# A change to a kernel

A Trainium2 kernel in raw Bass. Each change is traced through the code before it is run; then its result is given, and at the end why.

## The kernel

This version passes the check below.

~~~python
from contextlib import ExitStack
from functools import partial
import concourse.bass as bass
from concourse import mybir
ALU = mybir.AluOpType
ACT = mybir.ActivationFunctionType
F32 = mybir.dt.float32
BF16 = mybir.dt.bfloat16
I32 = mybir.dt.int32
P = 128
TABLES = 5
QUAD = 4
LOAD_TILES = 10
EDGE_SLOTS = 4
SUM_SLOTS = 4
NODE_P = 125
WIDE_P = 112
TAIL_WINDOWS = 7
X_WINDOWS = 10
GROUP = 32
EPS = 1e-5
def gnn_kernel(nc, x, src, dst, edge, cent, vor, z_in, z_out, w_cent, b_cent, w_vor, b_vor, w_sum, b_sum,
               tables, out):
    N, D = x.shape
    E, F = edge.shape
    DEG = z_in.shape[0]
    KZ = DEG // P
    FULL = E // P
    REST = E - FULL * P
    NT = FULL + (REST > 0)
    NQ = -(-NT // QUAD)
    NW = N // NODE_P
    ROWS = tables[0].shape[0]
    assert N == NW * NODE_P and NODE_P <= P and NW <= P and ROWS == NW * P >= N + P and F == P
    assert REST > 0 and FULL % LOAD_TILES == 0 and DEG % P == 0
    assert NW % X_WINDOWS == 0
    NTP = NQ * QUAD
    NLOAD = FULL // LOAD_TILES
    ZERO_COPIES = 8
    ZERO_COLS = NW * F // ZERO_COPIES
    tail_sizes = [2]
    while sum(tail_sizes) < NW:
        left = NW - sum(tail_sizes)
        tail_sizes.append(min(TAIL_WINDOWS, left - 2) if left > 2 else left)
    tail_start = [sum(tail_sizes[:c]) for c in range(len(tail_sizes) + 1)]
    NTAIL = len(tail_sizes)
    table_of = [0] * 4 + [0, 1] * 4 + [0, 1, 2] * 4 + [0, 1, 2, 3] * 4
    table_of += [i % TABLES for i in range(NT - len(table_of))]
    turn = [table_of[:i].count(t) for i, t in enumerate(table_of)]
    def tiles(q):
        return range(min(QUAD, NT - q * QUAD))
    side = [[] for _ in range(NQ)]
    HIST_SLOTS = 1 + NQ // 2
    side[0].append(("keys", 1))
    for h in range(NQ):
        side[1 + h // 2].append(("hist", h))
    for w in range(NW):
        side[HIST_SLOTS - NW + w].append(("stats", w))
    side[HIST_SLOTS].append(("degrees", 0))
    for w in range(NW + 1):
        side[HIST_SLOTS + 1 + 2 * w].append(("node", w))
    assert not side[NQ - 1]
    with ExitStack() as ctx:
        def sb(name, shape, dt=F32):
            return ctx.enter_context(nc.sbuf_tensor(name, shape, dt))
        def sem(name):
            return ctx.enter_context(nc.semaphore(name))
        base = sb("base", [P, NW, D])
        edge_ring = sb("edge_ring", [P, EDGE_SLOTS * LOAD_TILES * F])
        edge_last = sb("edge_last", [P, F])
        summed = sb("summed", [P, SUM_SLOTS, QUAD * F])
        same = sb("same", [P, 2, QUAD * P])
        index_area = sb("index_area", [P, 4 * NTP])
        src_i = index_area[:, 0:NT].bitcast(I32)
        key_f = index_area[:, NTP:2 * NTP]
        halves = index_area[:, 2 * NTP:4 * NTP].bitcast(BF16).rearrange("p (k t) -> p k t", k=4)
        scratch = sb("scratch", [P, 5 * 512])
        dst_i = scratch[:, 0:NT].bitcast(I32)
        z_f = scratch[:, 0:2 * KZ * D]
        pre = scratch[:, 0:1024].rearrange("p (b n) -> p b n", b=2)
        gate = scratch[:, 1024:2048].rearrange("p (b n) -> p b n", b=2)
        normed = scratch[:, 2048:2560].rearrange("p (b n) -> p b n", b=2)
        z_parts = sb("z_parts", [P, 3, 2 * KZ * D], BF16)
        zeros = z_parts[:, :, :].rearrange("p a b -> p (a b)").bitcast(F32)[:, 0:ZERO_COLS]
        hot_hi = sb("hot_hi", [P, 2, P, 2, QUAD], BF16)
        hot_lo = sb("hot_lo", [P, 2, NW, 2, QUAD], BF16)
        z_hot = sb("z_hot", [P, 2, 2, KZ, NODE_P], BF16)
        ident = sb("ident", [P, P])
        ident_b = sb("ident_b", [P, P], BF16)
        weigh_bits = sb("weigh_bits", [P, P // GROUP], I32)
        look_bits = sb("look_bits", [P, P // GROUP], I32)
        weigh, look = weigh_bits[:, :].bitcast(F32), look_bits[:, :].bitcast(F32)
        seen = sb("seen", [P, 2, QUAD, P // GROUP])
        iota_hi = sb("iota_hi", [P, P, 2, QUAD], BF16)
        iota_lo = sb("iota_lo", [P, NW, 2, QUAD], BF16)
        dummy_i = sb("dummy_i", [P, 1], I32)
        dummy = sb("dummy_row", [P, 1])
        bins = sb("bins", [P, KZ])
        earlier = sb("earlier", [P, 2, QUAD])
        divert = sb("divert", [P, 2, QUAD])
        vec_cols = sb("vec_cols", [P, 2, NW])
        rows_b = sb("rows_b", [P, 5, D])
        w_sb = sb("w_sb", [P, D])
        stats = sb("stats", [P, 2, 6])
        meanvar = sb("meanvar", [P, NW, 2])
        rstd = sb("rstd", [P, 3, NW])
        shift = sb("shift", [P, NW])
        outdeg = sb("outdeg", [P, NW])
        degc = sb("degc", [P, 2, NW])
        pair = scratch[:, 0:4 * F].rearrange("p (b n) -> p b n", b=2)
        sumT = scratch[:, 4 * F:6 * F].rearrange("p (b n) -> p b n", b=2)
        tail = [edge_ring[:, 0:TAIL_WINDOWS * TABLES * F], index_area[:, 0:TAIL_WINDOWS * TABLES * F]]
        tail = [t.rearrange("p (w t f) -> p w t f", t=TABLES, f=F) for t in tail]
        bank = [ctx.enter_context(nc.psum_tensor(f"bank{i}", [P, 512], F32)) for i in range(8)]
        ps_src = bank[0:2]
        ps_sum = bank[2:4]
        ps_out_count, ps_in_count = bank[4][:, 0:NW], bank[5][:, 0:NW]
        ps_deg = [bank[6], bank[4]]
        ps_z = [bank[7], bank[5]]
        ps_seen = [b[:, 0:QUAD * (P // GROUP)].rearrange("p (t g) -> p t g", t=QUAD) for b in ps_src]
        ps_sumT = bank[0:2]
        ps_y = bank[2:4]
        s_idx_in = [sem("s_src_in"), sem("s_dst_in")]
        s_const_in = sem("s_const_in")
        s_z_in = sem("s_z_in")
        s_zeroed = [sem(f"s_zeroed{i}") for i in range(2)]
        s_edge = [sem(f"s_edge{i}") for i in range(EDGE_SLOTS)]
        s_edge_last = sem("s_edge_last")
        s_x = [sem(f"s_x{i}") for i in range(NW // X_WINDOWS)]
        s_scatter = [sem(f"s_scatter{t}") for t in range(TABLES)]
        s_tail = [sem(f"s_tail{i}") for i in range(2)]
        s_out = sem("s_out")
        s_made = sem("s_made")
        s_fill = sem("s_fill")
        s_cleared = sem("s_cleared")
        s_keys = sem("s_keys")
        s_chain = sem("s_chain")
        s_srow = sem("s_srow")
        s_same = sem("s_same")
        s_seen = sem("s_seen")
        s_rows = sem("s_rows")
        s_comb = sem("s_comb")
        s_evac = sem("s_evac")
        s_hot = sem("s_hot")
        s_count = sem("s_count")
        s_mean = sem("s_mean")
        s_var = sem("s_var")
        s_root = sem("s_root")
        s_deg = sem("s_deg")
        s_degrow = sem("s_degrow")
        s_zhot = sem("s_zhot")
        s_z = sem("s_z")
        s_pre = sem("s_pre")
        s_norm = sem("s_norm")
        s_gate = sem("s_gate")
        s_node = sem("s_node")
        s_pair = sem("s_pair")
        s_sumT = sem("s_sumT")
        s_sumT_sb = sem("s_sumT_sb")
        s_y = sem("s_y")
        s_fin = sem("s_fin")
        def load_of(w):
            return max(c for c in range(NTAIL) if tail_start[c] <= w)
        def edges_of(g):
            s = g % EDGE_SLOTS
            n = LOAD_TILES * F
            return edge_ring[:, s * n:(s + 1) * n], edge[0:FULL * P, :].rearrange(
                "(p t) f -> p (t f)", p=P)[:, g * n:(g + 1) * n]
        def by_partition(ap):
            return ap.rearrange("(p w) d -> p w d", w=NW)
        def store(act, c):
            w0, w1 = tail_start[c:c + 2]
            act.wait_ge(s_fin, w1)
            for p0, p1 in ((0, WIDE_P), (WIDE_P, NODE_P)):
                act.dma_start(by_partition(out)[p0:p1, w0:w1, :], base[p0:p1, w0:w1, :]).then_inc(s_out, 16)
        block = ctx.enter_context(nc.Block())
        @block.sync
        def _(sp):
            sp.dma_start(src_i[:, 0:FULL], src[0:FULL * P].rearrange("(p t) -> p t", p=P)).then_inc(s_idx_in[0], 16)
            def load(g):
                a, b = edges_of(g)
                sp.dma_start(a, b).then_inc(s_edge[g % EDGE_SLOTS], 16)
            def feed(g):
                if g >= EDGE_SLOTS:
                    sp.wait_ge(s_comb, ((g - EDGE_SLOTS + 1) * LOAD_TILES - 1) // QUAD + 1)
                load(g)
            load(0)
            sp.wait_ge(s_cleared, 1)
            pieces = [(t, a) for t in range(TABLES) for a in range(ZERO_COPIES)]
            for n, (t, a) in enumerate(pieces):
                if n >= 2:
                    sp.wait_ge(s_zeroed[n % 2], 16 * (n // 2))
                table = tables[t].rearrange("r f -> (r f)").rearrange("(p a c) -> p a c", p=P, a=ZERO_COPIES)
                sp.dma_start(table[:, a, :], zeros).then_inc(s_zeroed[n % 2], 16)
                if n == 1:
                    sp.dma_start(dst_i[:, 0:FULL], dst[0:FULL * P].rearrange("(p t) -> p t", p=P)).then_inc(s_idx_in[1], 16)
                if a == ZERO_COPIES - 1:
                    feed(t + 1)
            def constants():
                sp.wait_ge(s_cleared, 4)
                sp.dma_start(edge_last[0:REST, :], edge[FULL * P:E, :]).then_inc(s_edge_last, 16)
                for k, v in enumerate((cent, vor)):
                    sp.dma_start(vec_cols[0:NODE_P, k, :], v.rearrange("(p w) o -> p (w o)", w=NW)).then_inc(s_const_in, 16)
                for k, v in enumerate((w_cent, w_vor, b_cent, b_vor, b_sum)):
                    row = v if k < 2 else v.rearrange("(o d) -> o d", o=1)
                    sp.dma_start(rows_b[:, k, :], row[0].partition_broadcast(P)).then_inc(s_const_in, 16)
                sp.dma_start(w_sb[:, :], w_sum).then_inc(s_const_in, 16)
            def z_tables():
                sp.wait_ge(s_keys, 2)
                for k, z in enumerate((z_in, z_out)):
                    sp.dma_start(z_f[:, k * KZ * D:(k + 1) * KZ * D].rearrange("p (c d) -> p c d", c=KZ),
                                 z.rearrange("(c p) d -> p c d", p=P)).then_inc(s_z_in, 16)
            def x_windows(i):
                sp.wait_ge(s_keys, 2)
                w0, w1 = i * X_WINDOWS, (i + 1) * X_WINDOWS
                for p0, p1 in ((0, WIDE_P), (WIDE_P, NODE_P)):
                    sp.dma_start(base[p0:p1, w0:w1, :], by_partition(x)[p0:p1, w0:w1, :]).then_inc(s_x[i], 16)
            later = [z_tables, constants] + [partial(x_windows, i) for i in range(len(s_x))]
            for g in range(TABLES + 1, NLOAD):
                feed(g)
                if g % 4 == 0 and later:
                    later.pop(0)()
            sp.wait_ge(s_comb, NQ)
            sp.wait_ge(s_rows, NQ)
            sp.wait_ge(s_count, NQ)
            for t in range(TABLES):
                sp.wait_ge(s_scatter[t], 16 * table_of.count(t))
            for c in range(NTAIL):
                w0, w1 = tail_start[c:c + 2]
                if c >= 2:
                    sp.wait_ge(s_sumT, tail_start[c - 1])
                for t in range(TABLES):
                    sp.dma_start(tail[c % 2][:, 0:w1 - w0, t, :], by_partition(tables[t])[:, w0:w1, :]).then_inc(s_tail[c % 2], 16)
            sp.wait_ge(s_out, 16 * 2 * NTAIL)
        @block.gpsimd
        def _(pool):
            g = nc.gpsimd
            g.iota(dummy_i[:, :], pattern=[[0, 1]], base=N, channel_multiplier=1).then_inc(s_made, 1)
            g.memset(ident[:, :], 0.0).then_inc(s_fill, 1)
            g.memset(weigh_bits[:, :], 0).then_inc(s_fill, 1)
            g.memset(look_bits[:, :], 0).then_inc(s_fill, 1)
            pool.wait_ge(s_fill, 3)
            fills = 3
            for a in range(P // GROUP):
                r = slice(a * GROUP, (a + 1) * GROUP)
                for bits, step in ((weigh_bits, -2), (look_bits, 2)):
                    g.iota(bits[r, a:a + 1], pattern=[[0, 1]], base=127 << 23,
                           channel_multiplier=step << 23).then_inc(s_fill, 1)
                    fills += 1
                    pool.wait_ge(s_fill, fills)
            g.affine_select(out=ident[:, :], in_=ident[:, :], compare_op=ALU.not_equal, fill=1.0, base=0,
                            pattern=[[-1, P]], channel_multiplier=1).then_inc(s_made, 1)
            g.iota(iota_hi[:, :, :, :], pattern=[[P, P], [0, 2 * QUAD]], base=0, channel_multiplier=0,
                   allow_small_or_imprecise_dtypes=True).then_inc(s_made, 1)
            g.iota(iota_lo[:, :, :, :], pattern=[[1, NW], [0, 2 * QUAD]], base=0, channel_multiplier=0,
                   allow_small_or_imprecise_dtypes=True).then_inc(s_made, 1)
            g.iota(bins[:, :], pattern=[[P, KZ]], base=0, channel_multiplier=1,
                   allow_small_or_imprecise_dtypes=True).then_inc(s_made, 1)
            for q in range(NQ):
                pool.wait_ge(s_rows, q + 1)
                pool.wait_ge(s_evac, q + 1)
                for i in range(len(tiles(q))):
                    c = q * QUAD + i
                    t = table_of[c]
                    if turn[c] == 0:
                        for half in s_zeroed:
                            pool.wait_ge(half, 16 * (t + 1) * ZERO_COPIES // 2)
                    else:
                        pool.wait_ge(s_scatter[t], 16 * turn[c])
                    g.indirect_dma_start(tables[t][:, :], bass.IndirectOffsetOnAxis(src_i[:, c:c + 1], 0),
                                         summed[:, q % SUM_SLOTS, i * F:(i + 1) * F], None,
                                         compute_op=ALU.add).then_inc(s_scatter[t], 16)
        @block.vector
        def _(dve):
            v = nc.vector
            chained = [0]
            def link(ins):
                chained[0] += 1
                ins.then_inc(s_chain, 1)
                dve.wait_ge(s_chain, chained[0])
            v.memset(zeros, 0.0).then_inc(s_cleared, 1)
            dve.wait_ge(s_made, 1)
            v.tensor_copy(src_i[:, FULL:NT], dummy_i[:, :]).then_inc(s_cleared, 1)
            v.tensor_copy(dst_i[:, FULL:NT], dummy_i[:, :]).then_inc(s_cleared, 1)
            v.memset(edge_last[:, :], 0.0).then_inc(s_cleared, 1)
            v.tensor_copy(dummy[:, :], dummy_i[:, :])
            dve.wait_ge(s_made, 5)
            v.tensor_copy(ident_b[:, :], ident[:, :])
            for a in range(1, P // GROUP):
                link(v.memset(look[a * GROUP:(a + 1) * GROUP, 0:a], 4.0 ** GROUP))
            work = base[:, 0:4 * (NTP // D + 1), :].rearrange("p a b -> p (a b)")
            work_i, quot, rest, over = (work[:, k * NTP:k * NTP + NT] for k in range(4))
            work_i = work_i.bitcast(I32)
            def keys(k):
                whole = (src_i, dst_i)[k]
                dve.wait_ge(s_idx_in[k], 32)
                link(v.tensor_scalar(rest, whole, -(NW - 1) / 2, 1.0 / NW, ALU.add, ALU.mult))
                link(v.tensor_copy(work_i, rest))
                link(v.tensor_copy(quot, work_i))
                link(v.scalar_tensor_tensor(out=rest, in0=quot, scalar=-float(NW), in1=whole,
                                            op0=ALU.mult, op1=ALU.add))
                link(v.tensor_scalar(over, rest, float(NW), None, ALU.is_ge))
                link(v.tensor_tensor(quot, quot, over, ALU.add))
                link(v.scalar_tensor_tensor(out=rest, in0=over, scalar=-float(NW), in1=rest,
                                            op0=ALU.mult, op1=ALU.add))
                if k == 0:
                    link(v.scalar_tensor_tensor(out=key_f[:, 0:NT], in0=quot, scalar=float(P), in1=rest,
                                                op0=ALU.mult, op1=ALU.add))
                v.tensor_copy(halves[:, 2 + k, 0:NT], rest)
                v.tensor_scalar(halves[:, k, 0:NT], quot, float(P), None, ALU.mult).then_inc(s_keys, 1)
                dve.wait_ge(s_keys, k + 1)
            keys(0)
            def mark(ins):
                chained[0] += 1
                ins.then_inc(s_chain, 1)
                return chained[0]
            def need(count):
                dve.wait_ge(s_chain, count)
            def quad(q):
                n = len(tiles(q))
                c = q * QUAD
                dve.wait_ge(s_srow, q + 1)
                if q >= 2:
                    dve.wait_ge(s_comb, q - 1)
                v.tensor_tensor(same[:, q % 2, 0:n * P].rearrange("p (t j) -> p t j", t=n),
                                ps_src[q % 2][:, 0:n * P].rearrange("p (t j) -> p t j", t=n),
                                key_f[:, c:c + n].unsqueeze(2).to_broadcast([P, n, P]),
                                ALU.is_equal).then_inc(s_same, 1)
            def rows(q):
                n, b, c = len(tiles(q)), q % 2, q * QUAD
                dve.wait_ge(s_comb, q + 1)
                v.tensor_tensor(seen[:, b, 0:n, :], ps_seen[b][:, 0:n, :],
                                look.unsqueeze(1).to_broadcast([P, n, P // GROUP]), ALU.mult).then_inc(s_seen, 1)
                yield
                dve.wait_ge(s_seen, q + 1)
                m = mark(v.tensor_reduce(earlier[:, b, 0:n], seen[:, b, 0:n, :], mybir.AxisListType.X, ALU.add))
                yield
                need(m)
                if q >= 2:
                    dve.wait_ge(s_rows, q - 1)
                m = mark(v.tensor_scalar(divert[:, b, 0:n], earlier[:, b, 0:n], 2.0, dummy[:, 0:1],
                                         ALU.is_ge, ALU.mult))
                yield
                need(m)
                v.tensor_tensor(src_i[:, c:c + n], divert[:, b, 0:n], src_i[:, c:c + n],
                                ALU.max).then_inc(s_rows, 1)
            def hist(h):
                if h >= 2:
                    dve.wait_ge(s_count, h - 1)
                n, c = len(tiles(h)), h * QUAD
                for hot, iota, k, bins_ in ((hot_hi, iota_hi, 0, P), (hot_lo, iota_lo, 2, NW)):
                    last = v.tensor_tensor(hot[:, h % 2, :, :, 0:n],
                                           halves[:, k:k + 2, c:c + n].unsqueeze(1).to_broadcast([P, bins_, 2, n]),
                                           iota[:, :, :, 0:n], ALU.is_equal)
                    if k == 0:
                        yield
                last.then_inc(s_hot, 1)
                yield
            def stat(w):
                if w % X_WINDOWS == 0:
                    i = w // X_WINDOWS
                    dve.wait_ge(s_x[i], 32)
                if w >= 2:
                    dve.wait_ge(s_mean, w - 1)
                m = mark(v.bn_stats(stats[0:NODE_P, w % 2, :], base[0:NODE_P, w, :]))
                yield
                need(m)
                v.bn_aggr(meanvar[0:NODE_P, w, :], stats[0:NODE_P, w % 2, :]).then_inc(s_mean, 1)
                yield
                if w == NW - 1:
                    dve.wait_ge(s_mean, NW)
                    v.tensor_scalar(rstd[0:NODE_P, 0, :], meanvar[0:NODE_P, :, 1], EPS, None, ALU.add).then_inc(s_var, 1)
            def z_split():
                dve.wait_ge(s_z_in, 32)
                for half in s_zeroed:
                    dve.wait_ge(half, 16 * TABLES * ZERO_COPIES // 2)
                link(v.tensor_copy(z_parts[:, 0, :], z_f))
                link(v.tensor_tensor(z_f, z_f, z_parts[:, 0, :], ALU.subtract))
                link(v.tensor_copy(z_parts[:, 1, :], z_f))
                link(v.tensor_tensor(z_f, z_f, z_parts[:, 1, :], ALU.subtract))
                link(v.tensor_copy(z_parts[:, 2, :], z_f))
            def degrees():
                z_split()
                dve.wait_ge(s_count, NQ)
                v.tensor_copy(outdeg[:, :], ps_out_count)
                v.tensor_scalar(degc[:, 0, :], ps_in_count, DEG - 1.0, None, ALU.min)
                v.tensor_scalar(degc[:, 1, :], ps_out_count, DEG - 1.0, None, ALU.min)
                dve.wait_ge(s_root, 1)
                link(v.reciprocal(rstd[0:NODE_P, 2, :], rstd[0:NODE_P, 1, :]))
                v.scalar_tensor_tensor(out=shift[0:NODE_P, :], in0=meanvar[0:NODE_P, :, 0], scalar=-1.0,
                                       in1=rstd[0:NODE_P, 2, :], op0=ALU.mult, op1=ALU.mult).then_inc(s_deg, 1)
                dve.wait_ge(s_deg, 1)
                dve.wait_ge(s_const_in, 16 * 8)
            def node_args(w):
                b = w % 2
                if w >= 2:
                    dve.wait_ge(s_gate, w - 1)
                for k in range(2):
                    last = v.scalar_tensor_tensor(out=pre[0:NODE_P, b, k * D:(k + 1) * D], in0=rows_b[0:NODE_P, k, :],
                                                  scalar=vec_cols[0:NODE_P, k, w:w + 1], in1=rows_b[0:NODE_P, 2 + k, :],
                                                  op0=ALU.mult, op1=ALU.add)
                    if k == 0:
                        yield
                last.then_inc(s_pre, 1)
                yield
                dve.wait_ge(s_degrow, w + 1)
                if w >= 2:
                    dve.wait_ge(s_z, w - 1)
                for k in range(2):
                    last = v.tensor_tensor(z_hot[:, b, k, :, :],
                                           ps_deg[b][:, k * P:k * P + NODE_P].unsqueeze(1).to_broadcast([P, KZ, NODE_P]),
                                           bins[:, :].unsqueeze(2).to_broadcast([P, KZ, NODE_P]), ALU.is_equal)
                    if k == 0:
                        yield
                last.then_inc(s_zhot, 1)
                yield
            def node_sum(w):
                b = w % 2
                acc = base[0:NODE_P, w, :]
                dve.wait_ge(s_norm, w + 1)
                m = mark(v.tensor_tensor(acc, acc, normed[0:NODE_P, b, :], ALU.add))
                dve.wait_ge(s_gate, w + 1)
                for part in (gate[0:NODE_P, b, 0:D], gate[0:NODE_P, b, D:2 * D]):
                    yield
                    need(m)
                    m = mark(v.tensor_tensor(acc, acc, part, ALU.add))
                yield
                need(m)
                m = mark(v.scalar_tensor_tensor(out=acc, in0=rows_b[0:NODE_P, 4, :], scalar=outdeg[0:NODE_P, w:w + 1],
                                                in1=acc, op0=ALU.mult, op1=ALU.add))
                yield
                need(m)
                dve.wait_ge(s_z, w + 1)
                v.tensor_tensor(acc, ps_z[b][0:NODE_P, 0:D], acc, ALU.add).then_inc(s_node, 1)
                yield
            def in_turn(*works):
                works = list(works)
                while works:
                    works = [x for x in works if next(x, "done") != "done"]
            def side_work(q):
                for what, i in side[q]:
                    if what == "keys":
                        keys(i)
                    elif what == "hist":
                        yield from hist(i)
                    elif what == "stats":
                        yield from stat(i)
                    elif what == "degrees":
                        degrees()
                    else:
                        works = ([node_args(i)] if i < NW else []) + ([node_sum(i - 1)] if i > 0 else [])
                        while works:
                            works = [x for x in works if next(x, "done") != "done"]
                            yield
            quad(0)
            for q in range(NQ):
                if q + 1 < NQ:
                    quad(q + 1)
                if q == 0:
                    in_turn(rows(q))
                    in_turn(side_work(q))
                else:
                    in_turn(rows(q), side_work(q))
            def finish(w):
                dve.wait_ge(s_y, w + 1)
                v.tensor_tensor(base[0:NODE_P, w, :], ps_y[w % 2][0:NODE_P, 0:D], base[0:NODE_P, w, :], ALU.add).then_inc(s_fin, 1)
            dve.wait_ge(s_node, NW)
            for w in range(NW):
                c = load_of(w)
                dve.wait_ge(s_tail[c % 2], 16 * TABLES * (c // 2 + 1))
                if w >= 2:
                    dve.wait_ge(s_sumT, w - 1)
                part = tail[c % 2][:, w - tail_start[c], 0:4, :].rearrange("p t f -> p (t f)")
                v.tensor_tensor(pair[:, w % 2, :], part[:, 0:2 * F], part[:, 2 * F:4 * F], ALU.add).then_inc(s_pair, 1)
                if w >= 2:
                    finish(w - 2)
            finish(NW - 2)
            finish(NW - 1)
        @block.scalar
        def _(act):
            a = nc.scalar
            act.wait_ge(s_cleared, 3)
            for k, (v, to) in enumerate(((src, src_i), (dst, dst_i))):
                act.dma_start(to[0:REST, FULL:NT], v[FULL * P:E].rearrange("(p t) -> p t", t=1)).then_inc(s_idx_in[k], 16)
            for q in range(NQ):
                n = len(tiles(q))
                act.wait_ge(s_comb, q + 1)
                if q >= SUM_SLOTS:
                    for i in range(QUAD):
                        c = (q - SUM_SLOTS) * QUAD + i
                        act.wait_ge(s_scatter[table_of[c]], 16 * (turn[c] + 1))
                a.activation(summed[:, q % SUM_SLOTS, 0:n * F], ps_sum[q % 2][:, 0:n * F], ACT.Copy).then_inc(s_evac, 1)
                for what, i in side[q]:
                    if what == "degrees":
                        act.wait_ge(s_var, 1)
                        a.activation(rstd[0:NODE_P, 1, :], rstd[0:NODE_P, 0, :], ACT.Sqrt).then_inc(s_root, 1)
                    elif what == "node" and i < NW:
                        b = i % 2
                        if i == 0:
                            act.wait_ge(s_deg, 1)
                        if i >= 2:
                            act.wait_ge(s_node, i - 1)
                        a.activation(normed[0:NODE_P, b, :], base[0:NODE_P, i, :], ACT.Relu, bias=shift[0:NODE_P, i:i + 1],
                                     scale=rstd[0:NODE_P, 2, i:i + 1]).then_inc(s_norm, 1)
                        act.wait_ge(s_pre, i + 1)
                        a.activation(gate[0:NODE_P, b, :], pre[0:NODE_P, b, :], ACT.Sigmoid).then_inc(s_gate, 1)
            for w in range(NW):
                act.wait_ge(s_sumT, w + 1)
                if w >= 2:
                    act.wait_ge(s_y, w - 1)
                a.activation(sumT[:, w % 2, :], ps_sumT[w % 2][:, 0:P], ACT.Copy).then_inc(s_sumT_sb, 1)
                c = load_of(w)
                if c > 0 and w == tail_start[c] + 1:
                    store(act, c - 1)
            store(act, NTAIL - 1)
        @block.tensor
        def _(pe):
            t_ = nc.tensor
            def spread(q):
                if q >= 2:
                    pe.wait_ge(s_seen, q - 1)
                for t in tiles(q):
                    c = q * QUAD + t
                    for k, part in enumerate((0, 2)):
                        last = t_.matmul(ps_src[q % 2][:, t * P:(t + 1) * P],
                                         halves[:, part, c:c + 1].to_broadcast([P, P]),
                                         ident_b[:, :], start=(k == 0), stop=(k == 1))
                last.then_inc(s_srow, 1)
            def combine(q):
                pe.wait_ge(s_same, q + 1)
                if q >= 2:
                    pe.wait_ge(s_evac, q - 1)
                for t in tiles(q):
                    c = q * QUAD + t
                    if c < FULL:
                        g = c // LOAD_TILES
                        if t == 0 or c % LOAD_TILES == 0:
                            pe.wait_ge(s_edge[g % EDGE_SLOTS], 16 * (g // EDGE_SLOTS + 1))
                        at = (g % EDGE_SLOTS) * LOAD_TILES + c % LOAD_TILES
                        row = edge_ring[:, at * F:(at + 1) * F]
                    else:
                        pe.wait_ge(s_edge_last, 16)
                        row = edge_last[:, :]
                    t_.matmul(ps_sum[q % 2][:, t * F:(t + 1) * F], same[:, q % 2, t * P:(t + 1) * P], row,
                              start=True, stop=True)
                    last = t_.matmul(ps_seen[q % 2][:, t, :], same[:, q % 2, t * P:(t + 1) * P], weigh,
                                     start=True, stop=True)
                last.then_inc(s_comb, 1)
            def count(h):
                pe.wait_ge(s_hot, h + 1)
                for t in tiles(h):
                    for k, acc in enumerate((ps_out_count, ps_in_count)):
                        c = h * QUAD + t
                        last = t_.matmul(acc, hot_hi[:, h % 2, :, k, t], hot_lo[:, h % 2, :, k, t],
                                         start=(c == 0), stop=(c == NT - 1))
                last.then_inc(s_count, 1)
            def spread_degrees(w):
                if w >= 2:
                    pe.wait_ge(s_zhot, w - 1)
                for k in range(2):
                    last = t_.matmul(ps_deg[w % 2][:, k * P:k * P + NODE_P], degc[:, k, w:w + 1].to_broadcast([P, P]),
                                     ident[:, 0:NODE_P], start=True, stop=True)
                last.then_inc(s_degrow, 1)
            def pick_z(w):
                pe.wait_ge(s_zhot, w + 1)
                if w >= 2:
                    pe.wait_ge(s_node, w - 1)
                b, n = w % 2, 0
                for k in range(2):
                    for c in range(KZ):
                        for part in range(3):
                            at = (k * KZ + c) * D
                            last = t_.matmul(ps_z[b][0:NODE_P, 0:D], z_hot[:, b, k, c, :], z_parts[:, part, at:at + D],
                                             start=(n == 0), stop=(n == 6 * KZ - 1))
                            n += 1
                last.then_inc(s_z, 1)
            pe.wait_ge(s_keys, 1)
            pe.wait_ge(s_made, 5)
            spread(0)
            spread(1)
            for q in range(NQ):
                combine(q)
                for what, i in side[q - 1] if q > 0 else ():
                    if what == "hist":
                        count(i)
                    elif what == "degrees":
                        pe.wait_ge(s_deg, 1)
                        spread_degrees(0)
                    elif what == "node" and i < NW:
                        if i + 1 < NW:
                            spread_degrees(i + 1)
                        pick_z(i)
                if q + 2 < NQ:
                    spread(q + 2)
            def transpose_sum(w):
                pe.wait_ge(s_pair, w + 1)
                if w >= 2:
                    pe.wait_ge(s_sumT_sb, w - 1)
                c = load_of(w)
                parts = [pair[:, w % 2, 0:F], pair[:, w % 2, F:2 * F]]
                parts += [tail[c % 2][:, w - tail_start[c], t, :] for t in range(4, TABLES)]
                for k, part in enumerate(parts):
                    last = t_.matmul(ps_sumT[w % 2][:, 0:P], part, ident[:, :],
                                     start=(k == 0), stop=(k == len(parts) - 1))
                last.then_inc(s_sumT, 1)
            def project(w):
                pe.wait_ge(s_sumT_sb, w + 1)
                if w >= 2:
                    pe.wait_ge(s_fin, w - 1)
                t_.matmul(ps_y[w % 2][0:NODE_P, 0:D], sumT[:, w % 2, 0:NODE_P], w_sb[:, :], start=True, stop=True).then_inc(s_y, 1)
            transpose_sum(0)
            for w in range(NW):
                if w + 1 < NW:
                    transpose_sum(w + 1)
                project(w)
_INS = ['x', 'src', 'dst', 'edge_attr_128', 'node_vec1', 'node_vec1_n2', 'L0_gnn_z_in', 'L0_gnn_z_out',
        'L0_gnn_W_cent', 'L0_gnn_b_cent', 'L0_gnn_W_vor', 'L0_gnn_b_vor', 'L0_gnn_W_sum', 'L0_gnn_b_sum']
def kernel(**inputs):
    import numpy as _np
    import concourse.bacc as _bacc
    from concourse import mybir as _mybir
    from concourse.bass_utils import run_bass_kernel_spmd as _run
    nc = _bacc.Bacc("TRN2", target_bir_lowering=False, num_devices=1)
    arrays, aps = {}, {}
    for name in _INS:
        a = _np.ascontiguousarray(inputs[name])
        arrays[f"in_{name}_dram"] = a
        aps[name] = nc.dram_tensor(f"in_{name}_dram", a.shape, _mybir.dt.from_np(a.dtype), kind="ExternalInput").ap()
    n, d = inputs['x'].shape
    f = inputs['edge_attr_128'].shape[1]
    out = nc.dram_tensor("out_0_dram", (n, d), _mybir.dt.float32, kind="ExternalOutput").ap()
    tables = [nc.dram_tensor(f"table{t}", (n // NODE_P * P, f), _mybir.dt.float32).ap() for t in range(TABLES)]
    gnn_kernel(nc, aps['x'], aps['src'], aps['dst'], aps['edge_attr_128'], aps['node_vec1_n2'], aps['node_vec1'],
               aps['L0_gnn_z_in'], aps['L0_gnn_z_out'], aps['L0_gnn_W_cent'], aps['L0_gnn_b_cent'],
               aps['L0_gnn_W_vor'], aps['L0_gnn_b_vor'], aps['L0_gnn_W_sum'], aps['L0_gnn_b_sum'], tables, out)
    r = _run(nc, [arrays], core_ids=[0])
    return r.results[0]["out_0_dram"]
~~~

## The check

Each version is built for the chip and then run in the instruction-level simulator with its race detector on. The run must end, and the outputs must be finite and agree with the reference within bounds. A version can fail by a data race, a semaphore race, a deadlock, NaN or inf, wrong values, a read of memory that it has not written, or a refusal by the build. The simulator fills memory that was never written with NaN and refuses most reads of bytes that still belong to an earlier tile.

## Change 1, to the kernel above

~~~diff
--- before.py
+++ after.py
@@ -8,11 +8,12 @@
 BF16 = mybir.dt.bfloat16
 I32 = mybir.dt.int32
 P = 128
-TABLES = 5
+TABLES = 3
+PAIR = 2
 QUAD = 4
 LOAD_TILES = 10
 EDGE_SLOTS = 4
-SUM_SLOTS = 4
+SUM_SLOTS = 3
 NODE_P = 125
 WIDE_P = 112
 TAIL_WINDOWS = 7
@@ -31,8 +32,8 @@
     NQ = -(-NT // QUAD)
     NW = N // NODE_P
     ROWS = tables[0].shape[0]
-    assert N == NW * NODE_P and NODE_P <= P and NW <= P and ROWS == NW * P >= N + P and F == P
-    assert REST > 0 and FULL % LOAD_TILES == 0 and DEG % P == 0
+    assert N == NW * NODE_P and NODE_P <= P and NW <= P and ROWS == NW * P >= N + PAIR * P and F == P
+    assert NT % QUAD == 1 and REST > 0 and FULL % LOAD_TILES == 0 and DEG % P == 0
     assert NW % X_WINDOWS == 0
     NTP = NQ * QUAD
     NLOAD = FULL // LOAD_TILES
@@ -44,9 +45,11 @@
         tail_sizes.append(min(TAIL_WINDOWS, left - 2) if left > 2 else left)
     tail_start = [sum(tail_sizes[:c]) for c in range(len(tail_sizes) + 1)]
     NTAIL = len(tail_sizes)
-    table_of = [0] * 4 + [0, 1] * 4 + [0, 1, 2] * 4 + [0, 1, 2, 3] * 4
-    table_of += [i % TABLES for i in range(NT - len(table_of))]
-    turn = [table_of[:i].count(t) for i, t in enumerate(table_of)]
+    NP = -(-NT // PAIR)
+    table_of = [0] * 2 + [0, 1] * 2
+    table_of += [k % TABLES for k in range(NP - len(table_of))]
+    tiles_of = [min(PAIR, NT - PAIR * k) for k in range(NP)]
+    turn = [sum(n for t, n in zip(table_of[:k], tiles_of) if t == table_of[k]) for k in range(NP)]
     def tiles(q):
         return range(min(QUAD, NT - q * QUAD))
     side = [[] for _ in range(NQ)]
@@ -70,6 +73,8 @@
         edge_last = sb("edge_last", [P, F])
         summed = sb("summed", [P, SUM_SLOTS, QUAD * F])
         same = sb("same", [P, 2, QUAD * P])
+        cross = sb("cross", [P, 2, QUAD // PAIR, P])
+        matches = sb("matches", [P, QUAD // PAIR, P], BF16)
         index_area = sb("index_area", [P, 4 * NTP])
         src_i = index_area[:, 0:NT].bitcast(I32)
         key_f = index_area[:, NTP:2 * NTP]
@@ -90,11 +95,11 @@
         weigh_bits = sb("weigh_bits", [P, P // GROUP], I32)
         look_bits = sb("look_bits", [P, P // GROUP], I32)
         weigh, look = weigh_bits[:, :].bitcast(F32), look_bits[:, :].bitcast(F32)
-        seen = sb("seen", [P, 2, QUAD, P // GROUP])
+        seen = sb("seen", [P, 2, QUAD, P // GROUP + 1])
         iota_hi = sb("iota_hi", [P, P, 2, QUAD], BF16)
         iota_lo = sb("iota_lo", [P, NW, 2, QUAD], BF16)
         dummy_i = sb("dummy_i", [P, 1], I32)
-        dummy = sb("dummy_row", [P, 1])
+        dummy = sb("dummy_row", [P, QUAD])
         bins = sb("bins", [P, KZ])
         earlier = sb("earlier", [P, 2, QUAD])
         divert = sb("divert", [P, 2, QUAD])
@@ -107,7 +112,7 @@
         shift = sb("shift", [P, NW])
         outdeg = sb("outdeg", [P, NW])
         degc = sb("degc", [P, 2, NW])
-        pair = scratch[:, 0:4 * F].rearrange("p (b n) -> p b n", b=2)
+        pair = scratch[:, 0:2 * F].rearrange("p (b n) -> p b n", b=2)
         sumT = scratch[:, 4 * F:6 * F].rearrange("p (b n) -> p b n", b=2)
         tail = [edge_ring[:, 0:TAIL_WINDOWS * TABLES * F], index_area[:, 0:TAIL_WINDOWS * TABLES * F]]
         tail = [t.rearrange("p (w t f) -> p w t f", t=TABLES, f=F) for t in tail]
@@ -137,6 +142,8 @@
         s_chain = sem("s_chain")
         s_srow = sem("s_srow")
         s_same = sem("s_same")
+        s_cross = sem("s_cross")
+        s_matched = sem("s_matched")
         s_seen = sem("s_seen")
         s_rows = sem("s_rows")
         s_comb = sem("s_comb")
@@ -224,7 +231,7 @@
             sp.wait_ge(s_rows, NQ)
             sp.wait_ge(s_count, NQ)
             for t in range(TABLES):
-                sp.wait_ge(s_scatter[t], 16 * table_of.count(t))
+                sp.wait_ge(s_scatter[t], 16 * sum(n for k, n in enumerate(tiles_of) if table_of[k] == t))
             for c in range(NTAIL):
                 w0, w1 = tail_start[c:c + 2]
                 if c >= 2:
@@ -261,12 +268,13 @@
                 pool.wait_ge(s_evac, q + 1)
                 for i in range(len(tiles(q))):
                     c = q * QUAD + i
-                    t = table_of[c]
-                    if turn[c] == 0:
+                    k = c // PAIR
+                    t = table_of[k]
+                    if c % PAIR == 0 and turn[k] == 0:
                         for half in s_zeroed:
                             pool.wait_ge(half, 16 * (t + 1) * ZERO_COPIES // 2)
-                    else:
-                        pool.wait_ge(s_scatter[t], 16 * turn[c])
+                    elif c % PAIR == 0:
+                        pool.wait_ge(s_scatter[t], 16 * turn[k])
                     g.indirect_dma_start(tables[t][:, :], bass.IndirectOffsetOnAxis(src_i[:, c:c + 1], 0),
                                          summed[:, q % SUM_SLOTS, i * F:(i + 1) * F], None,
                                          compute_op=ALU.add).then_inc(s_scatter[t], 16)
@@ -283,7 +291,9 @@
             v.tensor_copy(src_i[:, FULL:NT], dummy_i[:, :]).then_inc(s_cleared, 1)
             v.tensor_copy(dst_i[:, FULL:NT], dummy_i[:, :]).then_inc(s_cleared, 1)
             v.memset(edge_last[:, :], 0.0).then_inc(s_cleared, 1)
-            v.tensor_copy(dummy[:, :], dummy_i[:, :])
+            for t in range(QUAD):
+                v.tensor_scalar(dummy[:, t:t + 1], dummy_i[:, :], float(t % PAIR * P), None, ALU.add)
+            v.memset(seen[:, :, :, P // GROUP:], 0.0)
             dve.wait_ge(s_made, 5)
             v.tensor_copy(ident_b[:, :], ident[:, :])
             for a in range(1, P // GROUP):
@@ -326,20 +336,31 @@
                                 ps_src[q % 2][:, 0:n * P].rearrange("p (t j) -> p t j", t=n),
                                 key_f[:, c:c + n].unsqueeze(2).to_broadcast([P, n, P]),
                                 ALU.is_equal).then_inc(s_same, 1)
+                m = n // PAIR
+                if m:
+                    if q >= 2:
+                        dve.wait_ge(s_matched, q - 1)
+                    second = ps_src[q % 2][:, 0:m * PAIR * P].rearrange("p (k t j) -> p k t j", k=m, t=PAIR)[:, :, 1, :]
+                    first = key_f[:, c:c + m * PAIR].rearrange("p (k t) -> p k t", t=PAIR)[:, :, 0:1]
+                    v.tensor_tensor(cross[:, q % 2, 0:m, :], second, first.to_broadcast([P, m, P]),
+                                    ALU.is_equal).then_inc(s_cross, 1)
             def rows(q):
                 n, b, c = len(tiles(q)), q % 2, q * QUAD
                 dve.wait_ge(s_comb, q + 1)
-                v.tensor_tensor(seen[:, b, 0:n, :], ps_seen[b][:, 0:n, :],
+                v.tensor_tensor(seen[:, b, 0:n, 0:P // GROUP], ps_seen[b][:, 0:n, :],
                                 look.unsqueeze(1).to_broadcast([P, n, P // GROUP]), ALU.mult).then_inc(s_seen, 1)
                 yield
                 dve.wait_ge(s_seen, q + 1)
-                m = mark(v.tensor_reduce(earlier[:, b, 0:n], seen[:, b, 0:n, :], mybir.AxisListType.X, ALU.add))
+                if n >= PAIR:
+                    dve.wait_ge(s_matched, q + 1)
+                looks = P // GROUP + (n >= PAIR)
+                m = mark(v.tensor_reduce(earlier[:, b, 0:n], seen[:, b, 0:n, 0:looks], mybir.AxisListType.X, ALU.add))
                 yield
                 need(m)
                 if q >= 2:
                     dve.wait_ge(s_rows, q - 1)
-                m = mark(v.tensor_scalar(divert[:, b, 0:n], earlier[:, b, 0:n], 2.0, dummy[:, 0:1],
-                                         ALU.is_ge, ALU.mult))
+                m = mark(v.scalar_tensor_tensor(out=divert[:, b, 0:n], in0=earlier[:, b, 0:n], scalar=2.0,
+                                                in1=dummy[:, 0:n], op0=ALU.is_ge, op1=ALU.mult))
                 yield
                 need(m)
                 v.tensor_tensor(src_i[:, c:c + n], divert[:, b, 0:n], src_i[:, c:c + n],
@@ -470,8 +491,8 @@
                 dve.wait_ge(s_tail[c % 2], 16 * TABLES * (c // 2 + 1))
                 if w >= 2:
                     dve.wait_ge(s_sumT, w - 1)
-                part = tail[c % 2][:, w - tail_start[c], 0:4, :].rearrange("p t f -> p (t f)")
-                v.tensor_tensor(pair[:, w % 2, :], part[:, 0:2 * F], part[:, 2 * F:4 * F], ALU.add).then_inc(s_pair, 1)
+                part = tail[c % 2][:, w - tail_start[c], :, :]
+                v.tensor_tensor(pair[:, w % 2, :], part[:, 0, :], part[:, 1, :], ALU.add).then_inc(s_pair, 1)
                 if w >= 2:
                     finish(w - 2)
             finish(NW - 2)
@@ -482,14 +503,27 @@
             act.wait_ge(s_cleared, 3)
             for k, (v, to) in enumerate(((src, src_i), (dst, dst_i))):
                 act.dma_start(to[0:REST, FULL:NT], v[FULL * P:E].rearrange("(p t) -> p t", t=1)).then_inc(s_idx_in[k], 16)
+            def match(q):
+                act.wait_ge(s_cross, q + 1)
+                if q >= 2:
+                    act.wait_ge(s_rows, q - 1)
+                if q >= 1:
+                    act.wait_ge(s_matched, q)
+                m = len(tiles(q)) // PAIR
+                for k in range(m):
+                    last = a.activation(matches[:, k, :], cross[:, q % 2, k, :], ACT.Copy, scale=2.0,
+                                        accum_out=seen[:, q % 2, PAIR * k, P // GROUP:])
+                last.then_inc(s_matched, 1)
+            match(0)
             for q in range(NQ):
                 n = len(tiles(q))
                 act.wait_ge(s_comb, q + 1)
                 if q >= SUM_SLOTS:
-                    for i in range(QUAD):
-                        c = (q - SUM_SLOTS) * QUAD + i
-                        act.wait_ge(s_scatter[table_of[c]], 16 * (turn[c] + 1))
+                    for k in range((q - SUM_SLOTS) * QUAD // PAIR, (q - SUM_SLOTS + 1) * QUAD // PAIR):
+                        act.wait_ge(s_scatter[table_of[k]], 16 * (turn[k] + tiles_of[k]))
                 a.activation(summed[:, q % SUM_SLOTS, 0:n * F], ps_sum[q % 2][:, 0:n * F], ACT.Copy).then_inc(s_evac, 1)
+                if q + 1 < NQ and len(tiles(q + 1)) >= PAIR:
+                    match(q + 1)
                 for what, i in side[q]:
                     if what == "degrees":
                         act.wait_ge(s_var, 1)
@@ -528,6 +562,8 @@
                 last.then_inc(s_srow, 1)
             def combine(q):
                 pe.wait_ge(s_same, q + 1)
+                if len(tiles(q)) >= PAIR:
+                    pe.wait_ge(s_cross, q + 1)
                 if q >= 2:
                     pe.wait_ge(s_evac, q - 1)
                 for t in tiles(q):
@@ -541,8 +577,13 @@
                     else:
                         pe.wait_ge(s_edge_last, 16)
                         row = edge_last[:, :]
+                    second = t % PAIR == 1
+                    if second:
+                        t_.matmul(ps_sum[q % 2][:, t * F:(t + 1) * F], cross[:, q % 2, t // PAIR, :], first_row,
+                                  start=True, stop=False)
+                    first_row = row
                     t_.matmul(ps_sum[q % 2][:, t * F:(t + 1) * F], same[:, q % 2, t * P:(t + 1) * P], row,
-                              start=True, stop=True)
+                              start=not second, stop=True)
                     last = t_.matmul(ps_seen[q % 2][:, t, :], same[:, q % 2, t * P:(t + 1) * P], weigh,
                                      start=True, stop=True)
                 last.then_inc(s_comb, 1)
@@ -597,8 +638,7 @@
                 if w >= 2:
                     pe.wait_ge(s_sumT_sb, w - 1)
                 c = load_of(w)
-                parts = [pair[:, w % 2, 0:F], pair[:, w % 2, F:2 * F]]
-                parts += [tail[c % 2][:, w - tail_start[c], t, :] for t in range(4, TABLES)]
+                parts = [pair[:, w % 2, :]] + [tail[c % 2][:, w - tail_start[c], t, :] for t in range(2, TABLES)]
                 for k, part in enumerate(parts):
                     last = t_.matmul(ps_sumT[w % 2][:, 0:P], part, ident[:, :],
                                      start=(k == 0), stop=(k == len(parts) - 1))
~~~

### Trace

1. Hunks in order.
- Constants: `TABLES` 3, `PAIR` 2, `SUM_SLOTS` 3.
- Asserts: `ROWS >= N + PAIR*P`, `NT % QUAD == 1`.
- `table_of`, `tiles_of`, `turn` are now per pair of tiles.
- New SBUF `cross` (fp32), `matches` (bf16); `seen` gains a fifth column; `dummy` becomes [P, QUAD]; `pair` narrows to `scratch[:, 0:2F]`.
- New `s_cross`, `s_matched`.
- SP: final `s_scatter` counts.
- Pool: waits only for the first tile of a pair.
- DVE: `dummy` built with offset `t%2*P`; memset of `seen` column 4.
- `quad`: `cross` from `ps_src` and `key_f`.
- `rows`: reduce over 5 columns, `divert` from `dummy[:, 0:n]`.
- Tail: `pair` = table 0 + table 1.
- ACT: `match(q)` writes `matches` and `seen` column 4; evacuation waits per pair.
- PE: `combine` waits `s_cross`, adds a `cross` matmul; `transpose_sum` parts.

2. Asserts. The shapes are left out. `index_area` of 4·NTP must hold 7·5·128 = 4480, so NTP ≥ 1120. `ROWS >= N + 256` means 3·NW ≥ 256... NW·128 − NW·125 = 3·NW, so NW ≥ 86; with NW a multiple of 10 and ≤ 128 that is 90 to 120. The passing version required only 3·NW ≥ 128, NW ≥ 50. The passing code copies `dummy_i` [P,1] into `src_i[:, FULL:NT]` and NT = FULL+1, with FULL % 10 == 0. `side` needs HIST_SLOTS + 1 + 2·NW < NQ − 1, so NQ exceeds about 4·NW. For N = 10000, NW = 80 and 240 < 256 would fail the assert. For N = 12500, NW = 100 and 300 ≥ 256 holds. `base` holds NW·D·4 bytes: 40 KiB at NW = 80, 50 KiB at NW = 100 with D = 128. `work` needs 4·(NTP//D+1) ≤ NW. E = 160000 gives FULL = 1250, NT = 1251, 1251 % 4 = 3; E = 200000 gives FULL = 1562, not a multiple of 10; E = 160000 has REST = 0, which the passing assert forbids. `zeros` needs ZERO_COLS = 16·NW ≤ 3·KZ·D: for KZ·D = 512, NW ≤ 96. The printed lines do not fix N or E, so the asserts stay open. `scratch` holds `dst_i` in 2560 columns and `z_f` of 2·KZ·D ≤ 2560.

3. Pool, first trips. `table_of` = 0,0,0,1,0,1,0,1,2,0,... `turn[0]` = 0, `turn[1]` = 2. Tile 0 waits for zeroing, tile 1 issues with no wait into the same table. Can tiles 0 and 1 add into one row? A row of the first tile whose key matches a row of the second gets `accum_out` of 2·(matches) ≥ 2, so `earlier >= 2.0` diverts it to N+p. The second tile diverts to N+P+p through `dummy[:, t]`. The real rows are therefore disjoint and the dummy rows too. The second tile's sum carries the first tile's rows by `cross` as lhsT: out[j] = Σp cross[p,j]·first_row[p], plus its own. One row per key survives in the second tile, holding the full sum. The Trainium skill (DMA: Bandwidth & Descriptors) says two accumulating DMAs on the same bytes lose writes; these touch different rows. Whether the detector tracks indirect rows or the whole `tables[t][:, :]` is not printed. Pair 1 waits `s_scatter[0] >= 32` with exactly two DMAs issued, a full count. Each wait is for all DMAs issued on that table, so partial counts cannot meet it.

4. ACT evacuation wait `16*(turn[k]+tiles_of[k])`. Could later scatters fill this count? For q = 3, k = 0: wait `s_scatter[0] >= 32`. Pair 1 on table 0 is issued only after Pool saw 32, so 32 is reached by pair 0 alone. The same holds for every pair boundary. Slot q%3 is freed by quad q−3's two pairs, both waited on. No cycle: scatter q−3 needs `s_rows` q−2 and `s_evac` q−2, both earlier.

5. `cross` slot q%2, readers PE `combine(q)` and ACT `match(q)`. Rewriting in `quad(q+2)` waits `s_comb >= q+1` and `s_matched >= q+1`. Both closed. `spread(q+2)` overwrites `ps_src[q%2]` after `s_seen >= q+1`, from a later DVE op; `combine(q)` writes `ps_seen` into that bank after `s_cross >= q+1`. The only short quad is the last (n = 1), so counts stay q+1.

6. PSUM bits in `ps_sum`. For t = 1: `cross` matmul start=True, then `same` matmul start=False back to back in that bank; the `ps_seen` matmul goes to bank 0/1. No other first matmul lies between, so the pair accumulates. `first_row` for t = 1 is tile c−1; pairs start at even c and loads have 10 tiles, so both lie in one load. SP's `feed` waits `s_comb` past the load's last tile as before.

7. `seen` column 4. DVE writes it once: `v.memset(seen[:, :, :, P // GROUP:], 0.0)`, with no `then_inc`. ACT `match(0)` writes `seen[:, 0, 0, 4]` after `s_cross >= 1`. Is the memset ordered before? It is followed by many linked DVE ops and `s_cross` comes from a later DVE instruction; the Trainium skill (PSUM — Partial Sum Buffer) states the VectorE queue is strict FIFO, and the `link` waits follow it. `dummy` is likewise unsignalled and read much later, after chained waits. The read of `dummy_i` follows `s_made >= 1`. Columns for odd t keep zero from the memset.

8. `match(q)` against the reduce of `rows(q-2)`: waits `s_rows >= q-1`, whose instruction follows the reduce by `need(m)`. The reduce of `rows(q)` waits `s_matched >= q+1` and `s_seen`. DVE's write of columns 0:4 and ACT's of column 4 are different elements. `matches[:, k]` is rewritten after `s_matched >= q`. Only `last` increments; k = 0 is ahead in the same FIFO, writing another slice. `accum_out` has shape [P,1], fp32 in SBUF. Does each call start its accumulator afresh? The Trainium skill (ScalarE activation tables) says only that results add into the engine's accumulator; the reset and the legality of `scale=2.0` and `accum_out` with Copy are not printed.

9. Deadlock. ACT order: match(0), evac(0), match(1), ... match(q+1) needs `s_cross >= q+2` from `quad(q+1)`, issued before `rows(q)`, and `s_rows >= q`, from `rows(q-1)`, which needed match(q−1). `quad(q+1)` needs `s_matched >= q`, earlier on ACT. Does ACT side work block it? Side q sits after match(q+1). It waits `s_pre` i+1 from DVE side q, interleaved with `rows(q)`, which needs nothing of ACT's after match(q). DVE `node_sum(i-1)` waits on ACT side q−2. `degrees` waits `s_root`, ACT side q, after match(q+1), whose needs (`quad(q+1)`, `rows(q-1)`) are done. PE `pick_z` for side q−1 follows `combine(q)`; of PE, evac(q) needs only that. No cycle.

10. Zeroing and tail. 24 pieces, 12 per half; Pool waits 64·(t+1); `z_split` waits 192. `feed(1..3)` then from 4 on covers all loads. The tail sums tables 0, 1 on DVE and table 2 on PE; `pair` ends at 2F, clear of `sumT` at 4F. `s_tail` count is 16·3 per load.

11. Weighing. No traced line gives a certain fault. The riskiest new access is the second scatter of a pair into `tables[t][:, :]` with no wait; disjoint rows come from `accum_out` diverting matches and `t % PAIR * P` separating dummies. Open points are the detector's footprint for that DMA and the asserts on unseen shapes. The forecast is a pass, with a data race report as the first alternative.

Verdict before the run: it passes the check (chance of passing: 62 in 100).

### Result

The version passed the check.

## Why change 1 passed

A near version failed with a data race:

~~~text
RaceCondition: Single-core race (core 0)
WRITE(matches) without proper synchronization with prior op WRITE(matches) which is Activation instruction #3, but this WRITE is only synchronized with Activation instructions through #0.
Prior Instruction I-17588 : ACT Activation wait:S[s_cross]>=1 out=[dt.bfloat16@matches_set:[[128, 128], [1, 128]], dt.float32@seen_set+4:[[40, 128], [1, 1]]] in=[dt.float32@cross_set:[[512, 128], [1, 128]], 0, 2, 0] func=ActivationFunctionType.Copy 
[cut]
~~~

From that version to this one:

~~~diff
--- before.py
+++ after.py
@@ -34,5 +34,5 @@
     ROWS = tables[0].shape[0]
     assert N == NW * NODE_P and NODE_P <= P and NW <= P and ROWS == NW * P >= N + PAIR * P and F == P
-    assert REST > 0 and FULL % LOAD_TILES == 0 and DEG % P == 0
+    assert NT % QUAD == 1 and REST > 0 and FULL % LOAD_TILES == 0 and DEG % P == 0
     assert NW % X_WINDOWS == 0
     NTP = NQ * QUAD
@@ -75,5 +75,5 @@
         same = sb("same", [P, 2, QUAD * P])
         cross = sb("cross", [P, 2, QUAD // PAIR, P])
-        matches = sb("matches", [P, P], BF16)
+        matches = sb("matches", [P, QUAD // PAIR, P], BF16)
         index_area = sb("index_area", [P, 4 * NTP])
         src_i = index_area[:, 0:NT].bitcast(I32)
@@ -354,5 +354,6 @@
                 if n >= PAIR:
                     dve.wait_ge(s_matched, q + 1)
-                m = mark(v.tensor_reduce(earlier[:, b, 0:n], seen[:, b, 0:n, :], mybir.AxisListType.X, ALU.add))
+                looks = P // GROUP + (n >= PAIR)
+                m = mark(v.tensor_reduce(earlier[:, b, 0:n], seen[:, b, 0:n, 0:looks], mybir.AxisListType.X, ALU.add))
                 yield
                 need(m)
@@ -507,7 +508,9 @@
                 if q >= 2:
                     act.wait_ge(s_rows, q - 1)
+                if q >= 1:
+                    act.wait_ge(s_matched, q)
                 m = len(tiles(q)) // PAIR
                 for k in range(m):
-                    last = a.activation(matches[:, :], cross[:, q % 2, k, :], ACT.Copy, scale=2.0,
+                    last = a.activation(matches[:, k, :], cross[:, q % 2, k, :], ACT.Copy, scale=2.0,
                                         accum_out=seen[:, q % 2, PAIR * k, P // GROUP:])
                 last.then_inc(s_matched, 1)
~~~

The exposed place is `matches`, the output of the Copy activations in `match(q)`, which no instruction reads. In the near version it was `[P, P]` and both trips of `for k in range(m)` wrote `matches[:, :]`. The message names I-17588, which has `wait:S[s_cross]>=1` and accumulates to `seen_set+4`: that is `match(0)`, k = 0. The second writer is cut off; it is likely k = 1, issued next with no wait.

The rule comes from the message: a rewrite on the Activation engine needs a wait or an explicit drain covering the earlier write. The Trainium skill (PSUM — Partial Sum Buffer) calls the ScalarE queue strict FIFO, but the message does not accept that order as synchronization. Since `matches` is never read, this race likely would not change results on a chip (not run).

Two lines close it. `matches[:, k, :]` of `[P, QUAD // PAIR, P]` gives k = 0 and k = 1 separate bytes. `act.wait_ge(s_matched, q)` puts `match(q)` after the last activation of `match(q-1)`. The other waits do not: `s_rows >= q-1` and `s_cross >= q+1` lead back only to `match(q-2)`. Either line alone is not run. The unwaited second scatter of a pair holds through disjoint rows: `scale=2.0` with `accum_out` diverts matches, and `t % PAIR * P` separates dummy rows.

The trace in hindsight. Step 8 decided it: `matches[:, k]` rewritten "after `s_matched >= q`", with k = 0 "writing another slice". Step 11 ranked the scatter riskier; the near version's race was on `matches`.

Step 2 is false in "E = 160000 gives FULL = 1250, NT = 1251": REST = 0 there, so NT = 1250. Its "7·5·128 = 4480" is the count of the kernel before the change; with `TABLES = 3` a tail load holds 7·3·128 = 2688, so the changed version needs only NTP ≥ 672. Step 1's "reduce over 5 columns" misses the last quad: n = 1 gives `looks` = 4.

Step 2 guessed at left-out shapes; steps 3 and 8 left unprinted behaviour open. The pass settles, for build and simulator only, that the asserts hold, that Copy accepts `scale` with `accum_out` and gives agreeing values, and that the pair's scatters are not flagged.

To carry over. When an activation is added only for its `accum_out`, trace its unread main output as a real write: back-to-back calls with no wait or explicit drain between them need separate slices, and each reuse of a slice needs a wait or an explicit drain covering the earlier call, even on the same engine.
